# A change to a kernel

A Trainium2 kernel in Tile. Each change is traced through the code before it is run; then its result is given, and at the end why.

## The inputs

From the reference program:

~~~python
kernel_name = 'mk_conv_attn_hybrid_d2_conv_nchw128_f0ea8f'
~~~

The reference program's inputs, by name, type and shape:

~~~text
x: float32 [4, 128, 64, 64]
L0_conv_w_off: float32 [18, 128, 3, 3]
L0_conv_b_off: float32 [18]
L0_conv_w_mask: float32 [9, 128, 3, 3]
L0_conv_b_mask: float32 [9]
L0_conv_weight: float32 [128, 128, 3, 3]
L0_conv_bias: float32 [128]
L1_attn_rx_theta: float32 [8]
L1_attn_ry_theta: float32 [8]
L1_attn_w_comb: float32 [128, 128]
L1_attn_b_comb: float32 [128]
L1_attn_w1: float32 [512, 8]
L1_attn_b1: float32 [512]
L1_attn_w2: float32 [128, 512]
L1_attn_b2: float32 [128]
L1_attn_g1: float32 [128]
L1_attn_beta1: float32 [128]
L1_attn_g2: float32 [128]
L1_attn_beta2: float32 [128]
L1_ffn_router_w: float32 [128, 8]
L1_ffn_router_b: float32 [8]
L1_ffn_expert_w: float32 [8, 128, 128]
L1_ffn_expert_b: float32 [8, 128]
~~~

## The kernel

This version passes the check below. Parts that the changes do not touch are left out, as marked.

~~~python
import math
from contextlib import ExitStack
import concourse.bass as bass
import concourse.tile as tile
from concourse import mybir
from concourse.masks import make_identity
from concourse._compat import with_exitstack
F32 = mybir.dt.float32
I32 = mybir.dt.int32
F32R = mybir.dt.float32r
AF = mybir.ActivationFunctionType
ALU = mybir.AluOpType
# ... lines 13 to 18 stand in the diff
C = 128
HH = 64
WW = 64
NPOS = HH * WW
NBLK = NPOS // P
CH = 512
NCH = NPOS // CH
KK = 9
HEADS = 16
HD = 8
NGRP = 4
FFN = 512
NE = 8
TW = WW + 3
LO = -2.0
# ... lines 34 to 43 stand in the diff
QR = HEADS * QW + 24
PI2_A = 6.28125
PI2_B = 2.0 * math.pi - PI2_A
SIN = (-0.1666666596354223, 0.00833324210801853, -0.00019822735835019672, 2.6347445557912756e-06)
class Beside:
    STEP = 1.82
    RATE = 0.44
    LATE = 0.50
    def __init__(self):
        self.now = self.credit = self.dve = self.pool = self.bank = 0.0
# ... lines 54 to 59 stand in the diff
            self.queue.append(job)
            self._sort()
    def _sort(self):
        self.queue.sort(key=lambda j: (j["rank"], j["late"]))
    def _next(self, job):
        job["need"] = next(job["gen"], None)
        return job["need"] is not None
    def _run(self, job):
        pe, dve, lat, hold, _ = job["need"]
        end = self.now
        if pe:
            end = self.now + 0.45 + pe
# ... lines 72 to 75 left out
        if pe and hold is not None:
            self.bank = end
            self.lock = job if hold else None
        job["ready"] = end + lat if lat >= 0.0 and (pe or lat) else self.now
        self.floor = 0.0
        if not self._next(job):
            self.queue.remove(job)
        job["ready"] = max(job["ready"], self.floor)
    def _fits(self, job, backlog):
        pe, dve, lat, hold, after = job["need"]
        if max(job["ready"], after) > self.now + 0.3:
            return False
        if (dve or not pe) and self.dve - self.now > backlog:
            return False
        return not pe or hold is None or not (
            self.lock not in (None, job) or (self.lock is None and self.bank > self.now + 0.4)
# ... lines 92 to 97 stand in the diff
                job = next(
                    (j for j in self.queue
                     if (j["need"][0] > 0) == fills and self._fits(j, limit)), None
                )
                if job is None or (fills and self.credit - job["need"][0] < -self.LATE):
                    break
                self._run(job)
    def rank(self, name, rank):
        for j in self.queue:
            if j["name"] == name:
                j["rank"] = rank
        self._sort()
# ... lines 110 to 130 stand in the diff
            job = left[0] if left[0]["need"][3] is None else self.lock or left[0]
            self._run(job)
FREE = -1.0
def need(pe=0.0, dve=0.0, lat=0.0, hold=False, after=0.0):
    return pe, dve, lat, hold, after
def ve(n, ops=1):
    return ops * (0.17 + n / 960.0)
MM256 = 0.44
MM128 = 0.23
def tr(n):
    return 0.13 + 0.115 * n
# ... lines 142 to 164 left out
):
    nc = tc.nc
    NB = x.shape[0]
    xf = x.rearrange("b c h w -> b c (h w)")
    of = out.rearrange("b c h w -> b c (h w)")
    cpool = ctx.enter_context(tc.tile_pool(name="const", bufs=1))
    big = ctx.enter_context(tc.tile_pool(name="big", bufs=1))
    work = ctx.enter_context(tc.tile_pool(name="work", bufs=2))
    dram = ctx.enter_context(tc.tile_pool(name="table", bufs=1, space=DRAM))
# ... lines 174 to 176 left out
    beside = Beside()
    prepared = {}
    progress = {}
    featuring = []
    alone = []
    def misc(name):
        if alone:
            return ps_s.tile([P, 2, 512], F32, tag="sc", name=name)[:, 0, :]
        return ps_m.tile([P, 512], F32, tag="misc", name=name)
    def by_columns(dst, lhsT, rhs, start, stop):
        for c in range(0, P, 32):
            nc.tensor.matmul(
                dst[c : c + 32], lhsT=lhsT[:, c : c + 32], rhs=rhs, start=start, stop=stop
            )
    ident = cpool.tile([P, P], F32, name="ident")
    make_identity(nc, ident)
    expo = cpool.tile([P, 4], F32, name="expo")
# ... lines 194 to 210 left out
    grid_sb = load(grid, [P, NBLK, 18], "grid_sb")
    wconv_sb = load(wconv, [P, KK, C], "wconv_sb")
    bconv_sb = load(bconv.rearrange("o c -> c o"), [P, 1], "bconv_sb")
    rx_sb = load_bc(rx, HD, "rx_sb")
    ry_sb = load_bc(ry, HD, "ry_sb")
    wcomb_sb = load(wcomb, [P, C], "wcomb_sb")
    b1_sb = load(b1, [P, FFN // P], "b1_sb")
    w2_sb = load(w2, [P, FFN // P, C], "w2_sb")
    vec_sb = cpool.tile([P, 6, C], F32, name="vec_sb")
    for i in range(6):
        nc.scalar.dma_start(out=vec_sb[:, i, :], in_=vecs[i : i + 1, :].to_broadcast([P, C]))
# ... lines 222 to 225 left out
    rb_sb = load_bc(rb, NE, "rb_sb")
    ew_sb = load(ew, [P, NE, C], "ew_sb")
    eb_sb = load(eb, [NE, C], "eb_sb")
    w1_4 = work.tile([32, FFN], F32, tag="f2", name="w1_4", bufs=NF2)
    for i in range(4):
        nc.scalar.dma_start(out=w1_4[HD * i : HD * (i + 1), :], in_=w1)
# ... lines 232 to 245 stand in the diff
    def cosine(dst, a, n, r, cost):
        nc.vector.tensor_scalar(n, a, 1.0 / (2.0 * math.pi), ROUND, ALU.mult, ALU.add)
        nc.vector.tensor_scalar(n, n, ROUND, None, ALU.subtract)
        yield need(dve=2 * cost)
        for part in (PI2_A, PI2_B):
            nc.vector.scalar_tensor_tensor(a, n, -part, a, ALU.mult, ALU.add)
        yield need(dve=3 * cost)
        nc.vector.tensor_scalar(n, a, -1.0, -math.pi / 2.0, ALU.mult, ALU.add)
        nc.vector.scalar_tensor_tensor(a, a, -math.pi / 2.0, n, ALU.add, ALU.max)
        yield need(dve=2 * cost)
        nc.vector.tensor_tensor(n, a, a, ALU.mult)
        nc.vector.tensor_scalar(r, n, -SIN[-1], None, ALU.mult)
        yield need(dve=(len(SIN) - 1) * cost)
        for c in SIN[-2::-1]:
            nc.vector.scalar_tensor_tensor(r, r, -c, n, ALU.add, ALU.mult)
        yield need(dve=cost)
        nc.vector.scalar_tensor_tensor(dst, r, -1.0, a, ALU.add, ALU.mult)
# ... lines 263 to 275 stand in the diff
        t = big.tile([P, 4, QR], F32, name=f"fx{i}")
        nc.gpsimd.memset(t, 0.0)
        h = t[:, :, : HEADS * QW].rearrange("p j (h d) -> p j h d", d=QW)
# ... lines 279 to 294 stand in the diff
        ]
    x2d = parked([P, 4, C], "x2d", NB)
    fqd = parked([NGRP, P, 4, QG + 24], "fqd")
    kTd = parked([P * NGRP, CH], "kTd")
    qTd = parked([P * NGRP, CH], "qTd")
# ... lines 300 to 305 stand in the diff
    ]
    def group_norm(b, xc, got):
        st = work.tile([P, 8, 6], F32, tag="gn_st", name=f"gn_st{b}")
        for i in range(8):
            yield need(dve=ve(512))
            nc.vector.bn_stats(st[:, i, :], xc[:, 512 * i : 512 * (i + 1)])
        yield need(dve=0.3, lat=0.3)
        mv = work.tile([P, 2], F32, tag="gn_mv", name=f"gn_mv{b}")
        nc.vector.bn_aggr(mv, st)
        yield need(pe=0.31, dve=0.4, lat=0.3)
        pm = misc(f"gn_pm{b}")
# ... lines 317 to 320 left out
        nc.vector.tensor_tensor(d, mv[:, 0:1], mg, ALU.subtract)
        nc.vector.scalar_tensor_tensor(d, d, d, mv[:, 1:2], ALU.mult, ALU.add)
        yield need(pe=0.31, dve=0.2, lat=0.2)
        pv = misc(f"gn_pv{b}")
# ... lines 325 to 327 left out
        got.extend((mg, rs))
    def corner_table(b, xc, mg, rs, tab):
        tv = tab.rearrange("(y x) (k c) -> y x k c", x=TW, c=C)
        for ch in range(NBLK // 8):
            yield need(dve=ve(1024), lat=0.3)
            part = xc[:, 1024 * ch : 1024 * (ch + 1)]
            nc.vector.tensor_scalar(part, part, mg, rs, ALU.subtract, ALU.mult)
            tok = work.tile([P, 3, 4 * C], F32, tag="v", name=f"tok{b}_{ch}", bufs=NV)
            tok = tok.rearrange("p k (q c) -> p (k q) c", c=C)[:, :8]
            for i in range(0, 8, 4):
                yield need(pe=tr(4), dve=ve(512), lat=FREE)
                pt = misc(f"tok_ps{b}_{ch}_{i}")
                for n in range(4):
                    j = 8 * ch + i + n
                    nc.tensor.transpose(
                        pt[:, C * n : C * (n + 1)], xc[:, P * j : P * (j + 1)], ident
                    )
# ... lines 345 to 358 stand in the diff
        for half in range(2):
            blk = slice(HB * half, HB * (half + 1))
            def temp(name, n):
                return work.tile([P, HB, n], F32, tag="p2", name=f"{name}{b}_{half}", bufs=NP2)
            for n, k in enumerate((4, 0, 1, 2, 3, 5, 6, 7, 8)):
                for top in range(0, 8, 4):
                    last = n == KK - 1 and top == 4
                    yield need(pe=MM256, dve=ve(512) if last else 0.0, lat=0.2 if last else FREE, hold=not last)
                    if n == 0 and top == 0:
                        po = misc(f"om_ps{b}_{half}")
                        p3 = po.rearrange("p (h w) -> p h w", w=WW)
                    dy, dx = k // 3 - 1, k % 3 - 1
                    for c in range(4):
                        r0 = 32 * half + 8 * c
                        ra, rb_ = max(r0 + top, -dy), min(r0 + top + 4, HH - dy)
                        ca, cb = max(0, -dx), min(WW, WW - dx)
                        nc.tensor.matmul(
# ... lines 376 to 378 left out
                            start=(n == 0 and top == 0), stop=last,
                        )
            oc = work.tile([P, 512], F32, tag="p2", name=f"oc{b}_{half}", bufs=NP2)
# ... lines 382 to 384 left out
            pt = misc(f"oc_ps{b}_{half}")
# ... lines 386 to 402 left out
            nc.vector.tensor_scalar(fl, fl, ROUND, None, ALU.subtract)
            nc.vector.tensor_tensor(up, fl, p, ALU.is_gt)
            yield need(dve=ve(288, 2))
            nc.vector.tensor_tensor(fl, fl, up, ALU.subtract)
            nc.vector.tensor_tensor(p, p, fl, ALU.subtract)
# ... lines 408 to 412 left out
            nc.vector.tensor_scalar(
                ix, of_axis(fl, 0), float(TW), 2.0 * TW + 2.0, ALU.mult, ALU.add
# ... lines 415 to 417 left out
            nc.vector.tensor_scalar(up, p, -1.0, 1.0, ALU.mult, ALU.add)
            for dy in range(2):
                yield need(dve=ve(144, 3), lat=0.2)
                nc.vector.tensor_tensor(ix, of_axis(p if dy else up, 0), mk, ALU.mult)
                for dx in range(2):
                    nc.vector.tensor_tensor(
                        wt[:, blk, :, 2 * dy + dx], ix, of_axis(p if dx else up, 1), ALU.mult
# ... lines 425 to 432 stand in the diff
                nc.gpsimd.indirect_dma_start(
                    out=v[:, k, :], out_offset=None, in_=tab,
# ... lines 435 to 441 stand in the diff
            nc.vector.tensor_tensor(v4, v4, w12[:, :, None].to_broadcast([P, 12, C]), ALU.mult)
# ... lines 443 to 499 stand in the diff
            if i % 2 == 0:
                yield need(dve=2 * (ve(128) + 0.15))
            st = work.tile([P, 6], F32, tag=f"{tag}_st", name=f"{tag}_st", bufs=4)
            nc.vector.bn_stats(st, src[:, i, :])
            nc.vector.bn_aggr(mv[:, i, :], st)
        yield need(dve=0.2, lat=0.2)
        nc.vector.tensor_copy(mean, mv[:, :, 0])
        rsqrt(rstd, mv[:, :, 1], 1e-5, 4, f"{tag}_t")
    def normalized(dst, src, mean, rstd):
        for i in range(4):
            nc.vector.tensor_scalar(
                dst[:, i, :], src[:, i, :], mean[:, i : i + 1], rstd[:, i : i + 1],
                ALU.subtract, ALU.mult,
            )
    def features(b, ch, x2, mean, rstd):
        yield from layer_norm_stats(x2, mean, rstd, "lt")
        def temp(name, shape=(P, 4 * C), dt=F32):
            return work.tile(list(shape), dt, tag="p2", name=f"{name}{b}_{ch}", bufs=NP2)
        fx, f4 = fxs[ch % NFX]
# ... lines 519 to 525 stand in the diff
        nc.vector.tensor_tensor(a8, x8, rx_sb[:, None, :].to_broadcast([P, 64, HD]), ALU.add)
        yield from cosine(a, a, n, r, ve(512))
        c8 = a.rearrange("p (j h d) -> p j h d", j=4, d=HD)
        q8 = n.rearrange("p (j h d) -> p j h d", j=4, d=HD)
        yield need(dve=ve(64, 7))
        nc.vector.tensor_tensor(q8[:, :, :, 0], c8[:, :, :, 1], c8[:, :, :, 2], ALU.mult)
        for d in range(3, HD):
            nc.vector.tensor_tensor(q8[:, :, :, 0], q8[:, :, :, 0], c8[:, :, :, d], ALU.mult)
        yield need(dve=ve(64, 7), lat=0.2)
# ... lines 535 to 543 stand in the diff
            nc.tensor.transpose(pt[:, P * i : P * (i + 1)], n[:, P * i : P * (i + 1)], ident)
# ... lines 545 to 556 stand in the diff
        xs = big.tile([P, KK, CH], F32, tag="xs", name=f"xc{b}")
        xc = xs.rearrange("p k n -> p (k n)")[:, :NPOS]
        for i in range(4):
            nc.sync.dma_start(
# ... lines 561 to 566 stand in the diff
        yield from corner_table(b, xc, *got, tab)
# ... lines 568 to 573 stand in the diff
    def temp2(name, shape=(P, 4, C)):
        return work.tile(list(shape), F32, tag="f2", name=name, bufs=NF2)
    def transposed(src, tag, got):
        yield need(pe=tr(4), dve=ve(512), lat=0.2)
        pt = misc(f"{tag}_ps")
        for i in range(4):
            nc.tensor.transpose(pt[:, P * i : P * (i + 1)], src[:, i, :], ident)
        t = temp2(f"{tag}T", (P, 512))
        nc.vector.tensor_copy(t, pt)
        got.append(t)
    def attention_out(b, ch, r, aT, a4):
        yield need(dve=ve(512))
        nc.vector.tensor_tensor(r, r, bc4(b_comb), ALU.add)
        yield need(dve=ve(512), lat=0.2)
        nc.vector.tensor_tensor(aT, aT, a4.rearrange("p i c -> p (i c)"), ALU.mult)
        for i in range(4):
            if i % 2 == 0:
                yield need(pe=2 * MM128, dve=ve(512) if i else 0.0, lat=0.0 if i else FREE, hold=not i)
            if i == 0:
                po = misc(f"ao_ps{b}_{ch}")
            by_columns(
# ... lines 595 to 600 left out
        yield need(dve=ve(128, 4))
        normalized(a4, r, m, rs)
        yield need(dve=ve(512, 2), lat=0.2)
        nc.vector.tensor_tensor(a4, a4, bc4(g1), ALU.mult)
        nc.vector.tensor_tensor(a4, a4, bc4(beta1), ALU.add)
    def feed_forward(b, ch, x4, a4):
# ... lines 607 to 610 left out
        yield need(dve=3 * ve(32))
# ... lines 612 to 614 left out
        yield need(dve=ve(32, 4), lat=0.2)
# ... lines 616 to 619 left out
        yield need(pe=tr(4), dve=ve(512), lat=0.2)
# ... lines 621 to 635 left out
        yield need(dve=ve(512))
        nc.vector.tensor_tensor(a4, a4, bc4(b2), ALU.add)
        for i in range(4):
            for f in range(FFN // P):
                if f % 2 == 0:
                    last = i == 3 and f == 2
# ... lines 642 to 652 left out
        yield need(dve=ve(128, 4))
        normalized(a4, a4, m, rs)
        yield need(dve=ve(512, 2))
        nc.vector.tensor_tensor(a4, a4, bc4(g2), ALU.mult)
        nc.vector.tensor_tensor(a4, a4, bc4(beta2), ALU.add)
        yield need(dve=ve(512))
        nc.vector.tensor_tensor(x4, x4, a4, ALU.add)
    def experts(b, ch, x4):
# ... lines 661 to 663 left out
        yield need(dve=ve(128, 4), lat=0.2)
        u = temp2(f"u{b}_{ch}")
        normalized(u, x4, m, rs)
        got = []
# ... lines 668 to 676 left out
        yield need(pe=MM128, dve=ve(128), lat=0.2)
# ... lines 678 to 685 left out
        yield need(pe=tr(1), dve=ve(32, 3), lat=2.0)
        pt = misc(f"lt_ps{b}_{ch}")
# ... lines 688 to 708 left out
        yield need(dve=ve(32, 3), lat=0.2)
# ... lines 710 to 712 left out
        yield need(pe=tr(4), dve=ve(512), lat=0.2)
# ... lines 714 to 728 left out
        for i in range(4):
            ws = [temp2(f"eo{b}_{ch}_{i}_{hf}") for hf in range(2)]
            for hf in range(2):
                for part in range(2):
                    yield need(pe=MM256, dve=ve(512) if part else 0.0, lat=FREE, hold=not part)
                    if part == 0:
                        pe = misc(f"e_ps{b}_{ch}_{i}_{hf}")
                    e0 = 4 * hf + 2 * part
                    by_columns(
                        pe[:, 256 * part : 256 * (part + 1)], uT[:, P * i : P * (i + 1)],
                        ew_sb[:, e0 : e0 + 2, :].rearrange("p e c -> p (e c)"), True, True,
                    )
                nc.vector.tensor_tensor(
                    ws[hf], pe.rearrange("p (e c) -> p e c", c=C),
                    gt[:, i, 4 * hf : 4 * (hf + 1), None].to_broadcast([P, 4, C]), ALU.mult,
                )
            yield need(dve=ve(512))
            w = ws[0]
            nc.vector.tensor_tensor(w, w, ws[1], ALU.add)
            yield need(dve=ve(256) + ve(128, 2), lat=0.2)
            nc.vector.tensor_tensor(w[:, :2, :], w[:, :2, :], w[:, 2:4, :], ALU.add)
            nc.vector.tensor_tensor(w[:, 0, :], w[:, 0, :], w[:, 1, :], ALU.add)
# ... lines 751 to 757 stand in the diff
        rows = atd[b][ch].rearrange("g (h d) n -> (g h) d n", d=32)
        aT = temp2(f"aT{b}_{ch}", (P, CH))
        nc.sync.dma_start(out=aT, in_=rows[:, :HD])
        rd = work.tile([P, CH // HD], F32, tag="rd", name=f"rd{b}_{ch}")
        nc.sync.dma_start(out=rd, in_=rows[:, HD].rearrange("h (q n) -> h q n", q=HD))
# ... lines 763 to 787 stand in the diff
        st = work.tile([P, 4, 4, P], F32, tag="st", name=f"st{run}_{t}", bufs=1)
        beside.dve = max(beside.dve, beside.now + 0.9)
        for pr in range(2):
            nc.vector.transpose(
                out=st[:, :, 2 * pr : 2 * pr + 2, :].rearrange("p o h (q j) -> p o (h q) j", j=32),
                in_=es[pr].rearrange("p h (q o i) -> p o (h q) i", o=4, i=32),
# ... lines 794 to 810 stand in the diff
        for kt in range(4):
            e, landed = fetched.pop((run, kt))
            for half in range(2):
                yield need(pe=MM256, hold=None, after=landed)
                for t in (2 * half, 2 * half + 1):
                    for h in range(4):
                        nc.tensor.matmul(
                            acc[32 * h : 32 * (h + 1), P * kt : P * (kt + 1)],
                            lhsT=qf[:, t, QW * h : QW * h + 32],
                            rhs=e[:, :, h, 32 * t : 32 * (t + 1)],
                            start=False, stop=False,
                        )
# ... lines 823 to 828 stand in the diff
        active.append(True)
        while done:
            yield from finish(*done.pop(0))
        active.pop()
    def load_keys(b, g, c):
        k = work.tile([P, CH], F32R, tag="kT", name=f"kT{b}_{g}_{c}", bufs=NKT)
        nc.sync.dma_start(out=k.bitcast(F32), in_=kTd[b % 2][c][P * g : P * (g + 1)])
        q = work.tile([P, 4, QG + 24], F32, tag="qf", name=f"qf{b}_{g}_{c}", bufs=NKT)
        nc.sync.dma_start(out=q, in_=fqd[b % 2][c][g])
        keys[b, g, c] = (k, q)
    def load_queries(run):
        b, g, sc = runs[run][:3]
        if run not in queries and (b, sc) in prepared:
            q = work.tile([P, CH], F32R, tag="qT", name=f"qT{run}", bufs=3)
            nc.sync.dma_start(out=q.bitcast(F32), in_=qTd[b % 2][sc][P * g : P * (g + 1)])
            queries[run] = q
    def scores(run, t):
        b, g = runs[run][:2]
        ps = [
            ps_s.tile([P, 2, 512], F32, tag="sc", name=f"sc{run}_{t}_{pr}") for pr in range(2)
# ... lines 849 to 865 left out
        b, g, _, ts, _ = runs[run]
# ... lines 867 to 876 left out
    runs = []
    gives, takes = set(), {}
    for c in range(NCH):
        last = c == NCH - 1
        for sc in range(c):
            runs.append((0, 0, sc, range(4 * c, 4 * c + 4), LAST if last else MORE))
        runs.append((0, 0, c, range(4 * c + 4), WHOLE if last else FIRST))
    for b in range(NB):
        if b < NB - 1:
            order = [
                (g, sc) for i in range(0, NCH, 2) for g in range(NGRP) for sc in (i, i + 1)
            ]
        else:
            order = [(g, sc) for sc in range(NCH) for g in range(NGRP)]
        for g, sc in order:
            if (b, g) == (0, 0):
                continue
            taken = every[4 * sc - 4 : 4 * sc] if sc - 1 in SHARE[b] else ()
            shared = every[4 * sc + 4 : 4 * sc + 8] if sc in SHARE[b] else ()
            ts = [t for t in every if t not in taken and t not in shared]
            for i, t in enumerate(shared):
                ts.insert(3 + 7 * i, t)
                gives.add((len(runs), t))
            if taken:
                takes[len(runs)] = sc - 1
            runs.append((b, g, sc, ts, WHOLE))
    steps = [(run, t) for run, r in enumerate(runs) for t in r[3]]
    ends = [0]
    for r in runs:
# ... lines 906 to 916 stand in the diff
        if (b, g) == (0, 0):
            for c in (sc, t // 4):
                if prepared.get((b, c), beside.now + 1.0) > beside.now:
                    return False
                if (b, g, c) not in keys:
                    load_keys(b, g, c)
        load_queries(run)
        return True
    def left(run, c):
        ts = runs[run][3]
        used = [i for i, t in enumerate(ts) if t // 4 == c]
        return used[-1] if used else len(ts) - 6
    es = []
# ... lines 930 to 936 stand in the diff
                issued += 1
            elif issued <= n:
                if beside.has("prepare"):
# ... lines 940 to 945 stand in the diff
            following = runs[run + 1] if run + 1 < len(runs) else None
            at = n - ends[run]
            streaming = (b, g) == (0, 0)
            for m in (n, n + 1):
                if m < issued and steps[m] in gives:
                    gives.remove(steps[m])
# ... lines 952 to 956 left out
            if b + 1 < NB:
                share = (n - begun) / (of_batch[b] - 80 - begun)
                beside.rank("prepare", 2 if progress.get(b + 1, 0.0) > share else 0.5)
            beside.step(backlog)
            if issued <= n + LAG and issued < len(steps) and at_hand(issued):
                continue
            if t == ts[0]:
                acc = ps_a.tile([P, 512], F32, tag="acc", name=f"acc{run}")
                if not beside.has("prepare") and b + 1 < NB and (b + 1, 0) not in prepared:
                    beside.rate = beside.RATE
                    begun = n
                    beside.add("prepare", prepare(b + 1), 2)
            if following:
                if following[0] != b and at == 0:
                    beside.drain("prepare")
# ... lines 972 to 978 stand in the diff
                    fetch(run + 1, 1)
            if at == len(ts) - 1:
                beside.drain("turned")
            context(acc, run, t, es.pop(0))
            n += 1
            if at == 0 and run in takes:
                beside.add("turned", from_turned(run, acc), -1)
            if at < len(ts) - 1:
                continue
            beside.dve = max(beside.dve, beside.now + 1.9) + ve(512)
            if kind == FIRST:
                parts[sc] = temp2(f"part{sc}", (P, 512))
                nc.vector.tensor_copy(parts[sc], acc)
            elif kind == MORE:
                nc.vector.tensor_tensor(parts[sc], parts[sc], acc, ALU.add)
            else:
                cu = work.tile([P, 512], F32, tag="cu", name=f"cu{run}")
                if kind == LAST:
                    nc.vector.tensor_tensor(cu, parts.pop(sc), acc, ALU.add)
# ... lines 998 to 1005 stand in the diff
        return np.asarray(i[name])
    def taps(w):
        return w.transpose(1, 2, 3, 0).reshape(C, KK, -1)
    def row(name):
        return a(name).reshape(1, -1)
    pos = np.arange(NPOS)
    tap = np.arange(KK)
    gy = (pos // WW - 1)[:, None] + (tap // 3)[None, :]
    gx = (pos % WW - 1)[:, None] + (tap % 3)[None, :]
    grid = np.stack([gy, gx], -1).reshape(NBLK, P, 18).transpose(1, 0, 2).astype(np.float32)
    ch = np.arange(C)
# ... lines 1017 to 1044 left out
def kernel(**inputs):
# ... lines 1046 to 1051 left out
    for name, t in host_layout(inputs).items():
        arrays[f"in_{name}_dram"] = t
        args.append(
            nc.dram_tensor(
# ... lines 1056 to 1059 left out
    args.append(nc.dram_tensor("out_0_dram", shape, F32, kind="ExternalOutput").ap())
# ... lines 1061 to 1064 left out
~~~

## The check

Each version is built for the chip and then run in the instruction-level simulator with its race detector on. The run must end, and the outputs must be finite and agree with the reference within bounds. A version can fail by a data race, a semaphore race, a deadlock, NaN or inf, wrong values, a read of memory that it has not written, or a refusal by the build. The simulator fills memory that was never written with NaN and refuses most reads of bytes that still belong to an earlier tile. Tile gives a tile its slot at its first write; tiles of one tag take their slots in the order in which the code first writes them, while other ready work may be reordered; a deadlock over slots is found when the kernel is built.

## Change 1, to the kernel above

~~~diff
--- before.py
+++ after.py
@@ -13,6 +13,8 @@
 AX = mybir.AxisListType
 PE = mybir.EngineType.PE
 DVE = mybir.EngineType.DVE
+SP = mybir.EngineType.SP
+POOL = mybir.EngineType.Pool
 PSUM = bass.MemoryType.PSUM
 DRAM = bass.MemoryType.DRAM
 P = 128
@@ -34,10 +36,10 @@
 HI = HH + 0.5
 ROUND = 12582912.0
 LAG = 2
-SHARE = ((0, 2, 4, 6), (0, 1, 2, 3, 4, 5, 6)) * 2
+SHARE = ((0, 1, 2, 3, 4, 5, 6),) * 4
 NKT = 8
 NP2 = 8
-NV = 4
+NV = 3
 NF2 = 13
 QW = 12
 QG = 4 * QW
@@ -54,6 +56,16 @@
         self.lock = None
         self.rate = self.RATE
         self.queue = []
+        self.deferred = []
+    def later(self, when, emit):
+        self.deferred.append((when, emit))
+    def flush(self, until=None):
+        while self.deferred:
+            due = min(self.deferred, key=lambda d: d[0])
+            if until is not None and due[0] > until:
+                return
+            self.deferred.remove(due)
+            due[1]()
     def add(self, name, gen, rank, first=False):
         job = dict(name=name, gen=gen, rank=rank, late=not first, ready=self.now, need=None)
         if self._next(job):
@@ -92,6 +104,7 @@
         )
     def step(self, backlog):
         self.now += self.STEP
+        self.flush(self.now)
         self.credit = min(self.credit + self.rate, self.RATE)
         for fills, limit in ((False, min(0.8, backlog)), (True, backlog), (False, backlog)):
             for _ in range(1 if fills else 8):
@@ -110,21 +123,28 @@
     def has(self, name):
         return any(j["name"] == name for j in self.queue)
     def force(self, name):
-        job = next(j for j in self.queue if j["name"] == name)
-        if self.lock not in (None, job):
-            job = self.lock
-        pe, dve, lat, hold, after = job["need"]
-        self.now = max(self.now, job["ready"], after, self.dve - 2.0, self.bank if pe else 0.0)
+        def begin(job):
+            pe, dve, lat, hold, after = job["need"]
+            return max(self.now, job["ready"], after, self.dve - 2.0, self.bank if pe else 0.0)
+        jobs = [j for j in self.queue if j["name"] == name]
+        if self.lock in jobs:
+            jobs = [j for j in jobs if j is self.lock or not j["need"][0]]
+        elif self.lock is not None:
+            jobs = [self.lock]
+        job = min(jobs, key=begin)
+        self.now = begin(job)
         self.credit = 0.0
+        self.flush(self.now)
         self._run(job)
     def gathered(self):
-        self.pool = max(self.pool, self.now + 1.0) + 5.2
-        return self.pool + 6.0
+        self.pool = max(self.pool, self.now + 0.3) + 3.9
+        return self.pool + 2.8
     def powered(self):
         self.pool = max(self.pool, self.dve + 0.2) + 1.1
         self.floor = self.pool + 0.3
     def drain(self, name=None):
         while True:
+            self.flush()
             left = [j for j in self.queue if name is None or j["name"] == name]
             if not left:
                 return
@@ -232,14 +252,8 @@
     is_lo = cpool.tile([32, 1], F32, name="is_lo")
     is_hi = cpool.tile([32, 1], F32, name="is_hi")
     pick = ident[:32, :32].rearrange("p (r l d) -> p l r d", l=2, d=HD)
-    nc.vector.tensor_reduce(is_hi, pick[:, 0], AX.XY, ALU.add)
-    nc.vector.tensor_reduce(is_lo, pick[:, 1], AX.XY, ALU.add)
     w1_h = work.tile([32, FFN], F32R, tag="f2", name="w1_h", bufs=NF2)
     w1_x = cpool.tile([32, FFN], F32R, name="w1_x")
-    nc.vector.tensor_copy(w1_h, w1_4)
-    nc.vector.tensor_tensor(w1_4, w1_4, w1_h.bitcast(F32), ALU.subtract)
-    nc.vector.tensor_scalar(w1_h, w1_h.bitcast(F32), is_hi, None, ALU.mult)
-    nc.vector.scalar_tensor_tensor(w1_x, w1_4, is_lo, w1_h.bitcast(F32), ALU.mult, ALU.add)
     down = cpool.tile([P, NE], F32, name="down")
     for e in range(NE):
         nc.vector.memset(down[:, e : e + 1], float(NE - e))
@@ -263,13 +277,22 @@
     def rsqrt(dst, var, eps, n, tag):
         t = work.tile([P, n], F32, tag=tag, name=tag)
         nc.vector.tensor_scalar(t, var, eps, None, ALU.add)
-        nc.gpsimd.tensor_tensor(dst, t, expo[:, :n], ALU.pow)
+        beside.later(
+            beside.dve, lambda: nc.gpsimd.tensor_tensor(dst, t, expo[:, :n], ALU.pow)
+        )
         beside.powered()
     cry = cpool.tile([P, HD], F32, name="cry")
     cry_n = cpool.tile([P, HD], F32, name="cry_n")
     cry_r = cpool.tile([P, HD], F32, name="cry_r")
-    for _ in cosine(cry, ry_sb, cry_n, cry_r, 0.0):
-        pass
+    def settle():
+        nc.vector.tensor_reduce(is_hi, pick[:, 0], AX.XY, ALU.add)
+        nc.vector.tensor_reduce(is_lo, pick[:, 1], AX.XY, ALU.add)
+        nc.vector.tensor_copy(w1_h, w1_4)
+        nc.vector.tensor_tensor(w1_4, w1_4, w1_h.bitcast(F32), ALU.subtract)
+        nc.vector.tensor_scalar(w1_h, w1_h.bitcast(F32), is_hi, None, ALU.mult)
+        nc.vector.scalar_tensor_tensor(w1_x, w1_4, is_lo, w1_h.bitcast(F32), ALU.mult, ALU.add)
+        for _ in cosine(cry, ry_sb, cry_n, cry_r, 0.0):
+            pass
     NFX = 2
     fxs = []
     for i in range(NFX):
@@ -279,16 +302,14 @@
         nc.gpsimd.memset(h[:, :, :, HD : HD + 1], 1.0)
         fxs.append((t, h))
     NTAB = 2
-    tabs = []
+    tabs = [dram.tile([TW * TW, 4 * C], F32, name=f"tab{i}") for i in range(NTAB)]
     zero = work.tile([P, 3, 4 * C], F32, tag="v", name="zero", bufs=NV)[:TW, :2]
-    nc.vector.memset(zero, 0.0)
-    for i in range(NTAB):
-        t = dram.tile([TW * TW, 4 * C], F32, name=f"tab{i}")
-        tv = t.rearrange("(y x) c -> y x c", x=TW)
+    nc.gpsimd.memset(zero, 0.0)
+    def borders(tab):
+        tv = tab.rearrange("(y x) c -> y x c", x=TW)
         for s in (0, TW - 2):
             nc.sync.dma_start(out=tv[s : s + 2].rearrange("y x c -> x y c"), in_=zero)
             nc.sync.dma_start(out=tv[2 : TW - 2, s : s + 2, :], in_=zero[: TW - 4])
-        tabs.append(t)
     def parked(shape, name, n=2):
         return [
             [dram.tile(shape, F32, name=f"{name}{i}_{c}") for c in range(NCH)] for i in range(n)
@@ -300,6 +321,7 @@
     xtd = parked([P, 4, C], "xtd", NB)
     rdd = parked([HEADS, HD, CH // HD], "rdd", NB)
     atd = parked([NGRP, P, CH], "atd", NB)
+    smd = [dram.tile([32, KK, 4, 4, P], F32, name=f"smd{i}") for i in range(2)]
     etd = [
         [[dram.tile([P, 4, 4 * P], F32, name=f"etd{g}_{i}_{kt}") for kt in range(4)] for i in range(2)]
         for g in range(NGRP)
@@ -345,14 +367,17 @@
                 nc.vector.tensor_copy(
                     tok[:, i : i + 4, :], pt.rearrange("p (i c) -> p i c", c=C)
                 )
-            for par in range(2):
-                for k in range(4):
-                    y0 = 16 * ch + par + 2 - k // 2
-                    x0 = 2 - k % 2
-                    nc.sync.dma_start(
-                        out=tv[y0 : y0 + 15 : 2, x0 : x0 + WW, k, :].rearrange("y x c -> x y c"),
-                        in_=tok[WW * par : WW * (par + 1)],
-                    )
+            def put(ch=ch, tok=tok):
+                for par in range(2):
+                    for k in range(4):
+                        y0 = 16 * ch + par + 2 - k // 2
+                        x0 = 2 - k % 2
+                        queue = nc.scalar if b == 0 and k % 2 else nc.sync
+                        queue.dma_start(
+                            out=tv[y0 : y0 + 15 : 2, x0 : x0 + WW, k].rearrange("y x c -> x y c"),
+                            in_=tok[WW * par : WW * (par + 1)],
+                        )
+            beside.later(beside.dve, put)
     def offsets(b, xn, idx, wt):
         xn3 = xn.rearrange("p (h w) -> p h w", w=WW)
         HB = NBLK // 2
@@ -425,8 +450,10 @@
                     )
     def deform(b, tab, idx, wt):
         AHEAD = NV - 1
-        units = [(j, kg) for j in range(NBLK) for kg in range(3)]
-        def gather(j, kg):
+        units = [
+            (ch, kg, j) for ch in range(NCH) for kg in range(3) for j in range(4 * ch, 4 * ch + 4)
+        ]
+        def gather(_, kg, j):
             v = work.tile([P, 3, 4 * C], F32, tag="v", name=f"v{b}_{j}_{kg}", bufs=NV)
             for k in range(3):
                 kk = 3 * kg + k
@@ -435,7 +462,11 @@
                     in_offset=bass.IndirectOffsetOnAxis(ap=idx[:, j, kk : kk + 1], axis=0),
                 )
             return v, beside.gathered()
-        def weigh(v, landed, j, kg):
+        sent = 0.0
+        ahead = [gather(*units[n]) for n in range(AHEAD)]
+        for n, (ch, kg, j) in enumerate(units):
+            progress[b] = 0.1 + 0.9 * n / len(units)
+            v, landed = ahead.pop(0)
             v4 = v.rearrange("p k (q c) -> p (k q) c", c=C)
             w12 = wt[:, j, 3 * kg : 3 * kg + 3, :].rearrange("p k q -> p (k q)")
             yield need(dve=ve(1536), after=landed)
@@ -443,57 +474,78 @@
             yield need(dve=ve(768) + ve(384))
             nc.vector.tensor_tensor(v[:, :, : 2 * C], v[:, :, : 2 * C], v[:, :, 2 * C :], ALU.add)
             nc.vector.tensor_tensor(v[:, :, :C], v[:, :, :C], v[:, :, C : 2 * C], ALU.add)
-        ahead = [gather(*units[n]) for n in range(AHEAD)]
-        yield from weigh(*ahead[0], *units[0])
-        for n, (j, kg) in enumerate(units):
-            progress[b] = 0.1 + 0.9 * n / len(units)
+            yield need(dve=ve(384))
+            if j % 4 == 0:
+                beside.flush(sent)
+                tr9 = work.tile([P, 3, 4, 4, 32], F32, tag="tr", name=f"tr{b}_{ch}_{kg}", bufs=1)
+            for k in range(3):
+                nc.vector.transpose(
+                    out=tr9[:, k, :, j % 4, :],
+                    in_=v[:, k, :C].rearrange("p (c i) -> p c i", i=32),
+                )
             if n + AHEAD < len(units):
-                ahead.append(gather(*units[n + AHEAD]))
-            if n + 1 < len(units):
-                yield from weigh(*ahead[1], *units[n + 1])
-            v, _ = ahead.pop(0)
-            ch, i = divmod(j, 4)
-            if i == 0 and kg == 0:
-                sT = big.tile([P, KK, CH], F32, tag="xs", name=f"sT{b}_{ch}")
-                xr = work.tile([P, CH], F32, tag="p2", name=f"xr{b}_{ch}", bufs=NP2)
-                nc.sync.dma_start(out=xr, in_=xf[b, :, CH * ch : CH * (ch + 1)])
-            yield need(pe=tr(3), dve=ve(384), lat=FREE)
-            pt = misc(f"sT_ps{b}_{j}_{kg}")
-            for k in range(3):
-                nc.tensor.transpose(pt[:, P * k : P * (k + 1)], v[:, k, :C], ident)
-            nc.vector.tensor_copy(
-                sT[:, 3 * kg : 3 * kg + 3, P * i : P * (i + 1)],
-                pt[:, : 3 * P].rearrange("p (k c) -> p k c", c=P),
-            )
-            if i < 3 or kg < 2:
+                beside.later(beside.dve, lambda u=units[n + AHEAD]: ahead.append(gather(*u)))
+            if j % 4 < 3:
                 continue
-            for k in range(KK):
-                for hf in range(2):
-                    last = k == KK - 1 and hf == 1
-                    yield need(pe=MM256, dve=ve(512) if last else 0.0, lat=0.2 if last else FREE, hold=not last)
-                    if k == 0 and hf == 0:
-                        po = misc(f"conv_ps{b}_{ch}")
-                    by_columns(
-                        po[:, 256 * hf : 256 * (hf + 1)], wconv_sb[:, k, :],
-                        sT[:, k, 256 * hf : 256 * (hf + 1)], k == 0 and hf == 0, last,
+            while kg == 0 and len(featuring) > 1:
+                yield need(lat=1.0)
+            def put(ch=ch, kg=kg, tr9=tr9):
+                for o in range(4):
+                    nc.sync.dma_start(
+                        out=smd[ch % 2][:, 3 * kg : 3 * kg + 3, :, o].rearrange(
+                            "i k c n -> i (k c) n"
+                        ),
+                        in_=tr9[32 * o : 32 * (o + 1)].rearrange("p k c j t -> p (k c) (j t)"),
                     )
-            nc.vector.scalar_tensor_tensor(xr, po, bconv_sb, xr, ALU.add, ALU.add)
-            while featuring:
-                yield need(lat=1.0)
-            yield need(pe=tr(4), dve=ve(512))
-            pt = misc(f"x2_ps{b}_{ch}")
-            for k in range(4):
-                nc.tensor.transpose(pt[:, P * k : P * (k + 1)], xr[:, P * k : P * (k + 1)], ident)
-            x2 = work.tile([P, 4, C], F32, tag="p2", name=f"x2_{b}_{ch}", bufs=NP2)
-            nc.vector.tensor_copy(x2, pt.rearrange("p (i c) -> p i c", c=C))
-            nc.sync.dma_start(out=x2d[b][ch], in_=x2)
-            mean = work.tile([P, 4], F32, tag="lt_m", name=f"mean{b}_{ch}")
-            rstd = work.tile([P, 4], F32, tag="lt_r", name=f"rstd{b}_{ch}")
-            if b == 0:
-                yield from features(b, ch, x2, mean, rstd)
-            else:
+            sent = beside.dve
+            beside.later(sent, put)
+            if kg == 2:
+                while featuring:
+                    yield need(lat=1.0)
                 featuring.append(True)
-                beside.add("prepare", features(b, ch, x2, mean, rstd), 0.5, True)
+                beside.later(
+                    beside.dve + 0.1,
+                    lambda ch=ch: beside.add("prepare", convolved(b, ch), 0.5, True),
+                )
+        while featuring:
+            yield need(lat=1.0)
+    def convolved(b, ch):
+        xr = work.tile([P, CH], F32, tag="p2", name=f"xr{b}_{ch}", bufs=NP2)
+        nc.sync.dma_start(out=xr, in_=xf[b, :, CH * ch : CH * (ch + 1)])
+        yield need(lat=2.5)
+        sT = big.tile([P, KK, CH], F32, tag="xs", name=f"sT{b}_{ch}")
+        for c in range(4):
+            nc.sync.dma_start(
+                out=sT[32 * c : 32 * (c + 1)],
+                in_=smd[ch % 2][:, :, c].rearrange("i k o n -> i k (o n)"),
+            )
+        yield need(lat=6.0)
+        for k in range(KK):
+            for hf in range(2):
+                last = k == KK - 1 and hf == 1
+                yield need(pe=MM256, dve=ve(128, 4) if last else 0.0, lat=0.2 if last else FREE, hold=not last)
+                if k == 0 and hf == 0:
+                    po = misc(f"conv_ps{b}_{ch}")
+                by_columns(
+                    po[:, 256 * hf : 256 * (hf + 1)], wconv_sb[:, k, :],
+                    sT[:, k, 256 * hf : 256 * (hf + 1)], k == 0 and hf == 0, last,
+                )
+        for o in range(4):
+            of_block = xr.rearrange("p (j o t) -> p j o t", o=4, t=32)[:, :, o]
+            nc.vector.scalar_tensor_tensor(
+                of_block, po[:, P * o : P * (o + 1)].rearrange("p (j t) -> p j t", t=32), bconv_sb,
+                of_block, ALU.add, ALU.add,
+            )
+        yield need(pe=tr(4), dve=ve(512))
+        pt = misc(f"x2_ps{b}_{ch}")
+        for k in range(4):
+            nc.tensor.transpose(pt[:, P * k : P * (k + 1)], xr[:, P * k : P * (k + 1)], ident)
+        x2 = work.tile([P, 4, C], F32, tag="p2", name=f"x2_{b}_{ch}", bufs=NP2)
+        nc.vector.tensor_copy(x2, pt.rearrange("p (i c) -> p i c", c=C))
+        beside.later(beside.dve, lambda: nc.sync.dma_start(out=x2d[b][ch], in_=x2))
+        mean = work.tile([P, 4], F32, tag="lt_m", name=f"mean{b}_{ch}")
+        rstd = work.tile([P, 4], F32, tag="lt_r", name=f"rstd{b}_{ch}")
+        yield from features(b, ch, x2, mean, rstd)
     def layer_norm_stats(src, mean, rstd, tag):
         mv = work.tile([P, 4, 2], F32, tag=f"{tag}_mv", name=f"{tag}_mv")
         for i in range(4):
@@ -519,7 +571,10 @@
         xt, a, n, r = temp("xt"), temp("ra"), temp("rn"), temp("rr")
         yield need(dve=ve(128, 4))
         normalized(xt.rearrange("p (i c) -> p i c", c=C), x2, mean, rstd)
-        nc.sync.dma_start(out=xtd[b][ch].rearrange("p i c -> p (i c)"), in_=xt)
+        beside.later(
+            beside.dve,
+            lambda: nc.sync.dma_start(out=xtd[b][ch].rearrange("p i c -> p (i c)"), in_=xt),
+        )
         yield need(dve=ve(512, 2))
         a8 = a.rearrange("p (h d) -> p h d", d=HD)
         x8 = xt.rearrange("p (h d) -> p h d", d=HD)
@@ -535,9 +590,11 @@
         nc.vector.tensor_tensor(q8[:, :, :, 1], c8[:, :, :, 0], c8[:, :, :, 1], ALU.mult)
         for d in range(2, HD):
             nc.vector.tensor_tensor(q8[:, :, :, d], q8[:, :, :, d - 1], c8[:, :, :, d], ALU.mult)
-        nc.gpsimd.tensor_copy(f4[:, :, :, :HD], q8)
-        for g in range(NGRP):
-            nc.sync.dma_start(out=fqd[b % 2][ch][g], in_=fx[:, :, QG * g : QG * (g + 1) + 24])
+        beside.later(beside.dve, lambda: nc.gpsimd.tensor_copy(f4[:, :, :, :HD], q8))
+        def put_values():
+            for g in range(NGRP):
+                nc.sync.dma_start(out=fqd[b % 2][ch][g], in_=fx[:, :, QG * g : QG * (g + 1) + 24])
+        beside.later(beside.dve + 2.0, put_values)
         yield need(pe=tr(4), dve=ve(512, 2))
         pt = misc(f"fT_ps{b}_{ch}")
         for i in range(4):
@@ -545,12 +602,14 @@
         hi, lo = temp("hiT"), temp("loT")
         nc.vector.tensor_copy(hi.bitcast(F32R), pt)
         nc.vector.tensor_tensor(lo.bitcast(F32R), pt, hi, ALU.subtract)
-        for part, fT in enumerate((hi, lo)):
+        def put(part, fT):
             kd = kTd[b % 2][ch].rearrange("(h l r d) n -> l r h d n", l=2, r=2, d=HD)
             qd = qTd[b % 2][ch].rearrange("(h r l d) n -> l r h d n", l=2, r=2, d=HD)
             for rep in range(2):
                 nc.sync.dma_start(out=kd[part, rep], in_=fT)
                 nc.sync.dma_start(out=qd[part, rep], in_=fT)
+        beside.later(beside.dve - ve(512), lambda: put(0, hi))
+        beside.later(beside.dve, lambda: put(1, lo))
         prepared[b, ch] = beside.dve + 7.0
         featuring.clear()
     def prepare(b):
@@ -561,6 +620,9 @@
                 out=xc[:, 1024 * i : 1024 * (i + 1)], in_=xf[b, :, 1024 * i : 1024 * (i + 1)]
             )
         tab = tabs[b % NTAB]
+        if b == 0:
+            for t in tabs:
+                borders(t)
         yield need(lat=8.0)
         got = []
         yield from group_norm(b, xc, got)
@@ -568,6 +630,8 @@
         idx = work.tile([P, NBLK, KK], I32, tag="idx", name=f"idx{b}", bufs=1)
         wt = work.tile([P, NBLK, KK, 4], F32, tag="wt", name=f"wt{b}", bufs=1)
         yield from offsets(b, xc, idx, wt)
+        if b == 0:
+            settle()
         yield from deform(b, tab, idx, wt)
     def bc4(v):
         return v[:, None, :].to_broadcast([P, 4, C])
@@ -751,7 +815,11 @@
             nc.vector.tensor_tensor(x4[:, i, :], x4[:, i, :], w[:, 0, :], ALU.add)
         got = []
         yield from transposed(x4, f"y{b}_{ch}", got)
-        nc.sync.dma_start(out=of[b, :, CH * ch : CH * (ch + 1)], in_=got.pop())
+        y = got.pop()
+        beside.later(
+            beside.dve,
+            lambda: nc.sync.dma_start(out=of[b, :, CH * ch : CH * (ch + 1)], in_=y),
+        )
     def finish(b, ch):
         x4 = temp2(f"x4_{b}_{ch}")
         nc.sync.dma_start(out=x4, in_=x2d[b][ch])
@@ -763,25 +831,28 @@
         r = temp2(f"r{b}_{ch}")
         nc.sync.dma_start(out=r, in_=xtd[b][ch])
         yield need(lat=4.0)
-        yield need(dve=0.6)
+        yield need(dve=0.6, lat=0.1)
         nc.vector.reciprocal(rd, rd)
+        yield need(lat=3.5)
         nc.sync.dma_start(out=rdd[b][ch].rearrange("h q n -> (h q) n"), in_=rd)
+        yield need(lat=6.0)
         a4 = temp2(f"a4_{b}_{ch}")
         nc.sync.dma_start(
             out=a4.rearrange("p i c -> p (i c)"),
             in_=rdd[b][ch].rearrange("h q n -> h (q n)")[:, None, :].to_broadcast([HEADS, HD, CH]),
         )
-        yield need(lat=6.0)
         yield from attention_out(b, ch, r, aT, a4)
         yield from feed_forward(b, ch, x4, a4)
         yield from experts(b, ch, x4)
     def park_context(b, g, sc, cu):
-        nc.sync.dma_start(out=atd[b][sc][g], in_=cu)
-        groups[b, sc] = groups.get((b, sc), 0) + 1
-        if groups[b, sc] == NGRP:
-            done.append((b, sc))
-            if len(active) < 2:
-                beside.add("finish", finishing(), 1 + len(active))
+        def put():
+            nc.sync.dma_start(out=atd[b][sc][g], in_=cu)
+            groups[b, sc] = groups.get((b, sc), 0) + 1
+            if groups[b, sc] == NGRP:
+                done.append((b, sc))
+                if len(active) < 2:
+                    beside.add("finish", finishing(), 1 + len(active))
+        beside.later(beside.dve, put)
     def turn(es, run, t):
         b, g, sc = runs[run][:3]
         c, kt = divmod(t, 4)
@@ -794,17 +865,23 @@
             )
             beside.dve += ve(1024)
         turned = etd[g][sc % 2][kt].rearrange("(o i) r x -> r i o x", i=32)
-        for r in range(4):
-            nc.sync.dma_start(
-                out=turned[r], in_=st[32 * r : 32 * (r + 1)].rearrange("p o h x -> p o (h x)")
-            )
+        def put():
+            for r in range(4):
+                nc.sync.dma_start(
+                    out=turned[r], in_=st[32 * r : 32 * (r + 1)].rearrange("p o h x -> p o (h x)")
+                )
+            turning.discard((g, sc % 2, kt))
+        turning.add((g, sc % 2, kt))
+        beside.later(beside.dve, put)
     def fetch(run, kt):
+        if (runs[run][1], takes[run] % 2, kt) in turning:
+            beside.flush()
         e = work.tile([P, 4, 4, P], F32, tag="et", name=f"et{run}_{kt}", bufs=2)
         nc.sync.dma_start(
             out=e.rearrange("p r h x -> p (r h x)"),
             in_=etd[runs[run][1]][takes[run] % 2][kt].rearrange("p r x -> p (r x)"),
         )
-        fetched[run, kt] = e, beside.now + 9.0
+        fetched[run, kt] = e, beside.now + 12.0
     def from_turned(run, acc):
         b, g, sc = runs[run][:3]
         qf = keys[b, g, takes[run]][1]
@@ -823,6 +900,7 @@
             if kt + 2 < 4:
                 fetch(run, kt + 2)
     keys, queries = {}, {}
+    turning = set()
     fetched = {}
     groups, done, active = {}, [], []
     def finishing():
@@ -906,11 +984,6 @@
         ends.append(ends[-1] + len(r[3]))
     of_batch = {runs[i][0]: ends[i + 1] for i in range(len(runs))}
     parts = {}
-    alone.append(True)
-    beside.add("prepare", prepare(0), 2)
-    while (0, 0) not in prepared:
-        beside.force("prepare")
-    alone.clear()
     def at_hand(step):
         run, t = steps[step]
         b, g, sc = runs[run][:3]
@@ -930,7 +1003,13 @@
     moved = [0] * len(runs)
     n = issued = begun = 0
     beside.rate = 1.0
-    with tc.manual_schedule(engines={PE, DVE}):
+    with tc.manual_schedule(engines={PE, DVE, SP, POOL}):
+        alone.append(True)
+        beside.add("prepare", prepare(0), 2)
+        while (0, 0) not in prepared:
+            beside.force("prepare")
+        beside.flush()
+        alone.clear()
         while n < len(steps):
             if issued < len(steps) and issued <= n + LAG and at_hand(issued):
                 es.append(scores(*steps[issued]))
@@ -940,6 +1019,7 @@
                     beside.force("prepare")
                 else:
                     beside.now += beside.STEP
+                    beside.flush(beside.now)
                 continue
             run, t = steps[n]
             b, g, sc, ts, kind = runs[run]
@@ -972,7 +1052,10 @@
                 if at == min(4, len(ts) - 1):
                     load_queries(run + 1)
                 while following[:2] != (b, g) and moved[run] < NCH and left(run, moved[run]) <= at:
-                    load_keys(*following[:2], moved[run])
+                    beside.later(
+                        beside.now + 1.2 * beside.STEP,
+                        lambda k=(*following[:2], moved[run]): load_keys(*k),
+                    )
                     moved[run] += 1
                 if run + 1 in takes and at == len(ts) - 5:
                     fetch(run + 1, 0)
@@ -998,8 +1081,8 @@
                 else:
                     nc.vector.tensor_copy(cu, acc)
                 park_context(b, g, sc, cu)
-    alone.append(True)
-    beside.drain()
+        alone.append(True)
+        beside.drain()
 def host_layout(i):
     import numpy as np
     def a(name):
~~~

### Trace

1. The hunks in order.
- `SP`, `POOL`: engine names.
- `SHARE` now 0..6 for every batch; `NV` 4 to 3 (tag `v` slots).
- `Beside.later`/`flush`: deferred emission; `step`, `force`, `drain` flush; `gathered` times.
- `is_hi`, `is_lo`, `w1_h`, `w1_x`, `cry` writes move into `settle()`.
- `rsqrt`: the Pool `pow` is deferred.
- `zero` (tag `v`) memset on gpsimd; border DMAs move into `borders`.
- `smd`: two DRAM tiles `[32, KK, 4, 4, P]`.
- `corner_table` stores deferred, half on `nc.scalar` for b = 0.
- `deform`: new unit order, DVE transpose into `tr9` (tag `tr`, bufs 1), gathers deferred, `convolved` job (tags `xs`, `p2`, PSUM `misc`).
- `features`, `experts`, `park_context`, `turn`: stores deferred; `turning` set; `finish` yields moved.
- `prepare(0)`, the final drain, SP and Pool go under `manual_schedule`; `load_keys` deferred.

2. The order of emission now matters for data. Tile records dependences from the access history at trace time, so a reader emitted before its deferred writer gets no read-after-write edge. For each `later` writer the question is whether a flush comes before the reader is emitted.

3. `rsqrt`. The `pow` is due at `beside.dve`. `powered` sets `pool = max(pool, dve + 0.2) + 1.1` and `floor = pool + 0.3`, so at least `dve + 1.6`. `_run` ends with `job["ready"] = max(job["ready"], self.floor)`. In `step`, `_fits` needs `ready <= now + 0.3`, so `now >= dve + 1.3`, and `self.flush(self.now)` ran at the head of that step or the item was queued within it, in which case `dve` stands near `now` and the job does not fit. `force` sets `now = begin(job) >= ready` and flushes; `drain` flushes all before each `_run`. In `features` a `yield need(dve=ve(128, 4))` lies between the stats and `normalized`. The `pow` is emitted first.

4. Gathers and `ahead.pop(0)`. AHEAD = 2. Unit 0 pops v0 and defers gather 2; unit 1 pops v1 and defers gather 3; unit 2 pops at once after unit 1's transposes, with no yield between. Is gather 2 in `ahead` by then? It is due at D, the `dve` value after unit 0's transposes. Unit 1 has three runs costing `ve(1536)` = 1.77, `ve(768) + ve(384)` = 1.54 and `ve(384)` = 0.57. Before the third, `dve >= D + 3.31`. Under `force`, `now >= dve - 2.0 >= D + 1.31` and `flush(self.now)` precedes `_run`, so the gather is out. Under `step`, the third run needs `dve - now <= backlog`. The value of `backlog` and the `dve` update in `_run` (lines 72 to 75) are left out. For any backlog under 3.31, `now` has passed D; `now` rises only at the step head, where the flush follows. The 2.0 in `force` is the only printed bound of that kind.

5. Slots of tag `v`, three. `zero` takes one, and is read by `borders` at the start of `prepare(0)`, eight DMAs on SP before any `tok`; it is then released. `tok` 0, 1, 2 fill the slots. Does `tok` 3 get its first DVE write before `put` of chunk 0 is emitted? Each chunk adds `ve(1024)` + 2·`ve(512)` = 1.24 + 1.41 = 2.65 to `dve`, so chunk 3 begins more than 5 past put 0's due time, and the put is out. In `deform`, gather n+2 is emitted after unit n's transposes; live are v(n), v(n+1), v(n+2), three tiles, and v(n-1) was last read earlier on DVE. The count fits.

6. Table stores against the first gathers. Put 3 is due at the `dve` of the end of `corner_table`; `offsets` then runs 36 matmul steps on PE and many DVE steps over two halves before `gather(*units[0])`. The flush passes it long before. Borders cover rows and columns 0, 1, 65, 66 and are written before the interior stores that overlap them, a write-after-write edge in trace order.

7. `tr9`, one slot. At `j % 4 == 0`, `beside.flush(sent)` emits the previous `put` (due exactly `sent`; the test is `due[0] > until`) before the new tile's first write. The `while` yields before `sent = beside.dve` could at most delay that pairing. `smd[ch % 2]` is rewritten at ch + 2, kg 0; at ch + 1, kg 2, `while featuring` held until `convolved(ch)` ended, so its loads were emitted earlier. `convolved` is added at `dve + 0.1`, later than `sent`, and `flush` takes the minimum first, so the kg = 2 put precedes it.

8. Layout. Source v: partition 32o + t is a position in block j, free (c, i) is channel 32c + i. The Trainium skill, VectorE: DVE Perf Modes, states that the DVE transposes 32×32 blocks separately, so `tr9[32o + i, k, c, j, t]` holds channel 32c + i at position 32o + t. `smd[i, k, c, o, (j t)]` takes it; k stride 2048, c stride 512, so `(k c)` merges. The load gives `sT[32c + i, k, (o j t)]`. `po[:, P*o : P*(o+1)]` as (j t) matches `xr` viewed `p (j o t)` at o, position 128j + 32o + t. All nine k and four o, c are written. Operands: one PSUM input, SBUF inputs from partition 0.

9. Tag `xs`, one slot: `xc` is last read in `offsets`, before any `sT`; the closing `while featuring` holds `deform` until the last `convolved` ends. `prepared[b, ch] = dve + 7.0` lies past the puts at `dve` and `dve + 2.0`; for b > 0 `beside.drain("prepare")` flushes at loop head, also after the last job. After the `(0, 0)` loop `beside.flush()` runs.

10. `settle()`. `w1_4` holds one of 13 `f2` slots until it runs, before `deform(0)`, so before any `part` tile or `feed_forward` read of `cry`.

11. `finish`: `rdd` store and `a4` load are on SP in trace order, a yield apart. `fetch` flushes when its key is in `turning`. `st` has one slot; shared steps are 7 apart, about 12.7 time units, past the put's due time. `load_keys` is due 2.2 later; `left` gives the last use of chunk `moved`, and what is still deferred at the run's last step is emitted there by the `flush` in `beside.drain("turned")`. The key slot's last readers are emitted within those 1.2 steps or before, save for the chunk that the run reads last, whose last `context` read follows that `flush`. Lines 849 to 876 and 952 to 956 are left out.

12. Space: `v` loses 6144 bytes per partition; `tr9` adds 3·4·4·32·4 = 6144. The net is zero.

13. No certain fault appears. The possible ones are a slot deadlock from the now fixed SP and Pool order, a missing `keys` or `ahead` entry at build time, or an early `etd` overwrite under the wider `SHARE`, all resting on omitted lines. The riskiest new access is the rewrite of `tr9`, closed by `beside.flush(sent)`. The forecast is a pass.

Verdict before the run: it passes the check (chance of passing: 66 in 100).

### Result

The version passed the check. It also gave the right result on a Trainium2 chip.

## Why change 1 passed

A near version deadlocked:

~~~text
DeadlockException: Deadlock detected!
Tile sT0_7_5983 (needed by I-5984, InstDMACopy from kernel.py::513) is waiting for a slot of tag 'xs' of pool 'big' (bufs=1); all of that tag's slots are held by xc1_5958.
If the tiles on a line above must be live at the same time, raise bufs= for their tag or give some of them another tag.
  line 1139, in kernel: with _tile.TileContext(nc) as tc:
~~~

From that version to this one:

~~~diff
--- before.py
+++ after.py
@@ -37,5 +37,5 @@
 ROUND = 12582912.0
 LAG = 2
-SHARE = ((0, 2, 4, 6), (0, 1, 2, 3, 4, 5, 6)) * 2
+SHARE = ((0, 1, 2, 3, 4, 5, 6),) * 4
 NKT = 8
 NP2 = 8
@@ -138,6 +138,6 @@
         self._run(job)
     def gathered(self):
-        self.pool = max(self.pool, self.now + 1.0) + 5.2
-        return self.pool + 6.0
+        self.pool = max(self.pool, self.now + 0.3) + 3.9
+        return self.pool + 2.8
     def powered(self):
         self.pool = max(self.pool, self.dve + 0.2) + 1.1
@@ -463,4 +463,5 @@
                 )
             return v, beside.gathered()
+        sent = 0.0
         ahead = [gather(*units[n]) for n in range(AHEAD)]
         for n, (ch, kg, j) in enumerate(units):
@@ -474,7 +475,8 @@
             nc.vector.tensor_tensor(v[:, :, : 2 * C], v[:, :, : 2 * C], v[:, :, 2 * C :], ALU.add)
             nc.vector.tensor_tensor(v[:, :, :C], v[:, :, :C], v[:, :, C : 2 * C], ALU.add)
+            yield need(dve=ve(384))
             if j % 4 == 0:
+                beside.flush(sent)
                 tr9 = work.tile([P, 3, 4, 4, 32], F32, tag="tr", name=f"tr{b}_{ch}_{kg}", bufs=1)
-            yield need(dve=ve(384))
             for k in range(3):
                 nc.vector.transpose(
@@ -496,5 +498,6 @@
                         in_=tr9[32 * o : 32 * (o + 1)].rearrange("p k c j t -> p (k c) (j t)"),
                     )
-            beside.later(beside.dve, put)
+            sent = beside.dve
+            beside.later(sent, put)
             if kg == 2:
                 while featuring:
@@ -505,4 +508,6 @@
                     lambda ch=ch: beside.add("prepare", convolved(b, ch), 0.5, True),
                 )
+        while featuring:
+            yield need(lat=1.0)
     def convolved(b, ch):
         xr = work.tile([P, CH], F32, tag="p2", name=f"xr{b}_{ch}", bufs=NP2)
~~~

The place most open to breaking is the single slot of tag `xs`, shared by `xc{b}` and every `sT{b}_{ch}`. The change moved the first write of `sT` into the separate job `convolved`, which is added late through `beside.later(beside.dve + 0.1, ...)` and loads `sT` only after `yield need(lat=2.5)`. The closing `while featuring: yield need(lat=1.0)` in `deform` keeps `prepare(b)` in the queue until `features` of chunk 7 runs `featuring.clear()`. The code starts `prepare(b + 1)` only when `not beside.has("prepare")`, so `sT0_7` is written and read before `xc1` is loaded.

The near version lacks that loop. `deform(0)` ends while `convolved(0, 7)` is still deferred, the queue holds no "prepare" job, and `prepare(1)` loads `xc1` first. The message states the outcome: `sT0_7_5983` waits for a slot of tag 'xs' with bufs=1, held by `xc1_5958`. The message does not name the rest of the cycle; likely the readers of `xc1` stand behind work that needs `sT0_7` in the fixed engine order. The build found this deadlock, so no program reached a chip. Before the change, `sT` was written inside `deform` itself, which gave the same order. The near version also differs in `SHARE`, in the times of `gathered` and in lacking `beside.flush(sent)` before `tr9`; the loop was not run alone.

The rule comes from the code and the message: one slot, so each batch's `sT` tiles must finish before the next `xc` is written.

The trace in hindsight. Step 9 decided it: it named the one slot of `xs` and the closing `while featuring`, though it did not spell out that `xc1` is the tile kept out. The sums in steps 4, 5, 11 and 12 recount: 3.31, 2.64 (step 5's 2.65 adds rounded terms), 12.74 and 2.18, and 6144 bytes each way. Steps 3, 4 and 5 rested on the left-out `dve` update in `_run`, step 4 also on `backlog`; step 11 rested on the left-out bodies of `scores` and `context`. Step 13 ranked `tr9` riskiest; the near run points at `xs`. The pass settles the doubts about a slot deadlock, a missing `keys` or `ahead` entry, and an early `etd` overwrite for this build.

To carry over. When a change moves the first write of a one-slot tile into a job that is added later, check what keeps the next user of that tag from writing first. Look for any gap in which the test that starts the next user sees no job pending.
